# A change to a kernel

A Trainium2 kernel in Tile. Each change is traced through the code before it is run; then its result is given, and at the end why.

## The inputs

From the reference program:

~~~python
kernel_name = 'mk_adj_seq_d4_adj_256_b119c5'
~~~

The reference program's inputs, by name, type and shape:

~~~text
x: float32 [3327, 256]
adj: int32 [3327, 3327]
L0_gnn_Wt: float32 [64, 256]
L0_gnn_bt: float32 [64]
L0_gnn_Wa: float32 [1, 64]
L0_gnn_ba: float32 [1]
L0_gnn_Wp: float32 [256, 64]
L0_gnn_bp: float32 [256]
L0_gnn_gamma: float32 [256]
L0_gnn_beta: float32 [256]
L1_gnn_w_qkv: float32 [256, 768]
L1_gnn_w_proj: float32 [256, 256]
L1_gnn_b_proj: float32 [256]
L1_gnn_w1: float32 [256, 1024]
L1_gnn_b1: float32 [1024]
L1_gnn_w2: float32 [1024, 256]
L1_gnn_b2: float32 [256]
L1_gnn_g1: float32 [256]
L1_gnn_be1: float32 [256]
L1_gnn_g2: float32 [256]
L1_gnn_be2: float32 [256]
L2_gnn_w_qkv: float32 [256, 768]
L2_gnn_w_proj: float32 [256, 256]
L2_gnn_b_proj: float32 [256]
L2_gnn_w1: float32 [256, 1024]
L2_gnn_b1: float32 [1024]
L2_gnn_w2: float32 [1024, 256]
L2_gnn_b2: float32 [256]
L2_gnn_g1: float32 [256]
L2_gnn_be1: float32 [256]
L2_gnn_g2: float32 [256]
L2_gnn_be2: float32 [256]
L3_gnn_w_qkv: float32 [256, 768]
L3_gnn_w_proj: float32 [256, 256]
L3_gnn_b_proj: float32 [256]
L3_gnn_w1: float32 [256, 1024]
L3_gnn_b1: float32 [1024]
L3_gnn_w2: float32 [1024, 256]
L3_gnn_b2: float32 [256]
L3_gnn_g1: float32 [256]
L3_gnn_be1: float32 [256]
L3_gnn_g2: float32 [256]
L3_gnn_be2: float32 [256]
~~~

## The kernel

This version passes the check below. Parts that the changes do not touch are left out, as marked.

~~~python
from contextlib import ExitStack
import concourse.bass as bass
import concourse.tile as tile
from concourse import mybir
from concourse.masks import make_identity
from concourse._compat import with_exitstack
FP = mybir.dt.float32
BF = mybir.dt.bfloat16
I32 = mybir.dt.int32
U32 = mybir.dt.uint32
AF = mybir.ActivationFunctionType
ALU = mybir.AluOpType
AX = mybir.AxisListType
PSUM = bass.MemoryType.PSUM
DRAM = bass.MemoryType.DRAM
P = 128
N = 3327
D = 256
HEADS = 8
HD = D // HEADS
FF = 1024
H0 = 64
LAYERS = (1, 2, 3)
EPS = 1e-5
NEG0 = -9000000000000000.0
NEG = -1e30
SCALE = HD ** -0.5
NB = (N + P - 1) // P
NP = NB * P
LAST = N - (NB - 1) * P
ROWS = [P] * (NB - 1) + [LAST]
GROUPS = [list(range(g, min(g + 4, NB))) for g in range(0, NB, 4)]
FIN = [list(range(a, z)) for a, z in ((0, 4), (4, 8), (8, 12), (12, 16), (16, 20), (20, 23), (23, 25), (25, 26))]
CAPS = [34, 23, 22, 21, 20, 19, 19, 18, 18, 17, 17, 17, 16, 16, 15, 15, 15, 14, 14, 13, 13, 12, 12, 11, 10, 9]
LW = 40
BINS = 64
SEGS = 13
SEGW = 256
CAND = SEGS * 8
NODE = 2 * D + CAND + 1
KVW = 2 * D + 1
SLW = 2 * D + 16
SG = 4
SLOTS = 12
AHEAD = 3
NODES = 4
EARLY = 3
FH = FF // P // 2
ORDER = list(range(NB - 3, -1, -1)) + [NB - 2, NB - 1]
CHUNKS = [ORDER[k:k + 2][::-1] for k in range(0, NB - 2, 2)] + [[NB - 2], [NB - 1]]
@with_exitstack
def kernel_body(ctx: ExitStack, tc: tile.TileContext, ins, out: bass.AP):
    nc = tc.nc
    def wt(L, name):
        return ins[f"L{L}_gnn_{name}"]
    const = ctx.enter_context(tc.tile_pool(name="const", bufs=1))
    dram = ctx.enter_context(tc.tile_pool(name="dram", bufs=1, space=DRAM))
    small = ctx.enter_context(tc.tile_pool(name="small", bufs=4))
    ident = const.tile([P, P], FP, name="ident")
    make_identity(nc, ident)
    ident_bf = const.tile([P, P], BF, name="ident_bf")
    nc.vector.tensor_copy(ident_bf, ident)
    ones = const.tile([P, P], FP, name="ones")
    nc.vector.memset(ones, 1.0)
    zeros_bf = const.tile([1, 2 * P], BF, name="zeros_bf")
    nc.vector.memset(zeros_bf, 0.0)
    mhalf = const.tile([P, 4], FP, name="mhalf")
    nc.vector.memset(mhalf, -0.5)
    kv_dr = {L: dram.tile([NP, KVW if L == 1 else 2 * D], FP, name=f"kv{L}") for L in LAYERS}
    node_dr = dram.tile([NP, NODE], FP, name="node")
    cand_dr = dram.tile([NP, CAND + 1], FP, name="cand")
    q_dr = {L: dram.tile([P, NB, D], FP, name=f"q{L}") for L in LAYERS[1:]}
    perm = const.tile([P, NB], U32, name="perm")
    pv = const.tile([P, 3, 16], FP, name="pv")
    pf = const.tile([P, NB], FP, name="permf")
    lists = ctx.enter_context(tc.tile_pool(name="lists", bufs=1))
    idx = lists.tile([P, NB, LW], U32, name="idx")
    bias = lists.tile([P, NB, LW], FP, name="bias")
    found = lists.tile([P, NB, 2], FP, name="found")
    segb = lists.tile([P, SEGS, 8], FP, name="segb")
    for s in range(SEGS):
        nc.gpsimd.memset(segb[:, s, :], float(s * SEGW))
    wq_pool = ctx.enter_context(tc.tile_pool(name="wq", bufs=1))
    def load_wq(L):
        t = wq_pool.tile([P, 2, 3 * D], FP, tag="wq", name=f"wq{L}")
        nc.sync.dma_start(t, wt(L, "w_qkv").rearrange("(c p) n -> p c n", p=P))
        return t
    brow = const.tile([6, D], FP, name="brow")
    b3 = const.tile([6, 3, D], BF, name="b3")
    bsum = const.tile([3, 6, D], BF, name="bsum")
    ones3 = const.tile([3, P], BF, name="ones3")
    nc.vector.memset(ones3, 1.0)
    def bias_rows():
        for k in range(3):
            nc.vector.tensor_copy(b3[:, k, :], brow)
            if k < 2:
                nc.vector.tensor_sub(brow, brow, b3[:, k, :])
        for k in range(3):
            nc.sync.dma_start(bsum[k:k + 1, :, :], b3[:, k, :])
    def variances(views, name):
        n = len(views)
        mv = small.tile([P, 4, 2], FP, tag="mv", name=f"mv_{name}")
        for j, v in enumerate(views):
            st = small.tile([P, 6], FP, tag="st", name=f"st_{name}_{j}")
            nc.vector.bn_stats(st, v)
            nc.vector.bn_aggr(mv[:, j, :], st)
        r = small.tile([P, 4], FP, tag="rsig", name=f"rsig_{name}")
        nc.vector.tensor_scalar(r[:, :n], mv[:, :n, 1], EPS, None, ALU.add)
        return mv, r
    def powers(r, n):
        nc.gpsimd.tensor_tensor(r[:, :n], r[:, :n], mhalf[:, :n], ALU.pow)
    def moments(views, name):
        mv, r = variances(views, name)
        powers(r, len(views))
        return mv, r
    def normed(pool, views, mv, rs, name):
        n = len(views)
        nm = small.tile([P, 4], FP, tag="nmu", name=f"nmu_{name}")
        nc.vector.scalar_tensor_tensor(nm[:, :n], mv[:, :n, 0], -1.0, rs[:, :n], ALU.mult, ALU.mult)
        xns = []
        for j, v in enumerate(views):
            xn = pool.tile([P, D], FP, tag="xn", name=f"xn_{name}_{j}")
            nc.scalar.activation(xn, v, AF.Identity, bias=nm[:, j:j + 1], scale=rs[:, j:j + 1])
            xns.append(xn)
        return xns
    def turned(psum, dst, xns, gain, shift, name):
        pb = psum(f"pn_{name}").rearrange("p (c r) -> p c r", c=2)
        w = len(xns) * P
        for j, xn in enumerate(xns):
            for c in range(2):
                nc.tensor.transpose(pb[:, c, j * P:(j + 1) * P], xn[:, c * P:(c + 1) * P], ident)
        for c in range(2):
            nc.scalar.activation(dst[:, c, :w], pb[:, c, :w], AF.Identity,
                                 bias=shift[:, c:c + 1], scale=gain[:, c:c + 1])
    def norm_T(pool, psum, dst, views, gain, shift, name):
        mv, rs = moments(views, name)
        for j0 in range(0, len(views), 2):
            js = slice(j0, min(j0 + 2, len(views)))
            xns = normed(pool, views[js], mv[:, js, :], rs[:, js], f"{name}_{j0}")
            turned(psum, dst[:, :, j0 * P:], xns, gain, shift, f"{name}_{j0}")
    def gains(L, k):
        return pv[:, L - 1, 4 * k:4 * k + 2], pv[:, L - 1, 4 * k + 2:4 * k + 4]
    def qkv_rows(pool, psum, wq, hT, L, name):
        pk = psum(f"pk_{name}")
        for c in range(2):
            nc.tensor.matmul(pk, hT[:, c, :], wq[:, c, D:], start=(c == 0), stop=(c == 1))
        kv = pool.tile([P, 2 * D], FP, tag="kv", name=f"kvr_{name}")
        nc.scalar.copy(kv, pk)
        pq = psum(f"pq_{name}")
        for c in range(2):
            nc.tensor.matmul(pq[:, :D], hT[:, c, :], wq[:, c, :D], start=(c == 0), stop=(c == 1))
        q = pool.tile([P, D], FP, tag="qr", name=f"qr_{name}")
        nc.scalar.copy(q, pq[:, :D])
        return kv, q
    nodes_ = {}
    def node_rows(b):
        if b not in nodes_:
            nodes_[b] = lists.tile([P, NODE], FP, tag="node", bufs=NODES, name=f"node_{b}")
        nc.gpsimd.indirect_dma_start(
            out=nodes_[b], out_offset=None, in_=node_dr[:, :],
            in_offset=bass.IndirectOffsetOnAxis(ap=perm[:, b:b + 1], axis=0))
    def node_cand(b):
        nodes_[b] = lists.tile([P, NODE], FP, tag="node", bufs=NODES, name=f"node_{b}")
        nc.gpsimd.indirect_dma_start(
            out=nodes_[b][:, 2 * D:], out_offset=None, in_=cand_dr[:, :],
            in_offset=bass.IndirectOffsetOnAxis(ap=perm[:, b:b + 1], axis=0))
    def node_list(b):
        t = nodes_[b]
        cd = t[:, 2 * D:2 * D + CAND]
        nr = (CAPS[b] + 7) // 8
        w = 8 * nr
        cg = lists.tile([P, CAND], FP, tag="cg", bufs=2, name=f"cg_{b}")
        nc.vector.scalar_tensor_tensor(cg, cd, 0.0, segb.rearrange("p s k -> p (s k)"), ALU.is_gt, ALU.mult)
        nc.vector.tensor_add(cg, cg, cd)
        ls = lists.tile([P, LW], FP, tag="ls", bufs=2, name=f"ls_{b}")
        for k in range(nr):
            nc.vector.max(out=ls[:, 8 * k:8 * k + 8], in_=cg)
            if k < nr - 1:
                nc.vector.match_replace(out=cg, in_to_replace=ls[:, 8 * k:8 * k + 8], in_values=cg, imm_value=0.0)
        em = lists.tile([P, LW], FP, tag="em", bufs=2, name=f"em_{b}")
        own = lists.tile([P, 1], FP, tag="own", bufs=1, name=f"own_{b}")
        nc.vector.tensor_scalar(em[:, :w], ls[:, :w], 0.5, None, ALU.is_lt)
        nc.vector.tensor_scalar(own, pf[:, b:b + 1], 1.0, None, ALU.add)
        nc.vector.scalar_tensor_tensor(ls[:, :w], em[:, :w], own, ls[:, :w], ALU.mult, ALU.add)
        nc.vector.tensor_scalar(idx[:, b, :w], ls[:, :w], -1.0, None, ALU.add)
        nc.vector.tensor_scalar(bias[:, b, :w], em[:, :w], NEG, None, ALU.mult)
        nc.vector.tensor_reduce(found[:, b, 0:1], em[:, :w], AX.X, ALU.add)
        nc.scalar.copy(found[:, b, 1:2], t[:, 2 * D + CAND:])
    with ExitStack() as st, tc.manual_schedule():
        l0 = st.enter_context(tc.tile_pool(name="l0", bufs=1))
        l0w = st.enter_context(tc.tile_pool(name="l0w", bufs=2))
        ps_t = st.enter_context(tc.tile_pool(name="ps_t", bufs=2, space=PSUM))
        ps_a = st.enter_context(tc.tile_pool(name="ps_a", bufs=2, space=PSUM))
        ps_g = st.enter_context(tc.tile_pool(name="ps_g", bufs=4, space=PSUM))
        def big(name):
            return ps_g.tile([P, 512], FP, tag="g", name=name)
        x0 = l0.tile([P, NB, D], FP, name="x0")
        wt_raw = l0.tile([H0, D], FP, name="wt_raw")
        nc.scalar.dma_start(wt_raw, ins["L0_gnn_Wt"])
        wp_raw = l0.tile([P, 2, H0], FP, name="wp_raw")
        nc.scalar.dma_start(wp_raw, ins["L0_gnn_Wp"].rearrange("(c p) h -> p c h", p=P))
        nrow = 3 * D + 2 * H0 + 1
        row = l0w.tile([1, nrow], FP, tag="aT", bufs=3, name="row")
        o = 0
        for name, n in (("gamma", D), ("beta", D), ("bp", D), ("bt", H0), ("Wa", H0), ("ba", 1)):
            src = ins[f"L0_gnn_{name}"]
            nc.scalar.dma_start(row[:, o:o + n], src if len(src.shape) == 2 else src[None, :])
            o += n
        nc.vector.memset(x0[96:P, NB - 1, :], 0.0)
        for g, blocks in enumerate(GROUPS):
            full = [i for i in blocks if ROWS[i] == P]
            nc.sync.dma_start(x0[:, full[0]:full[0] + len(full), :],
                              ins["x"][full[0] * P:(full[-1] + 1) * P, :].rearrange("(k p) d -> p k d", p=P))
        for p0, p1 in ((0, 112), (112, LAST)):
            nc.sync.dma_start(x0[p0:p1, NB - 1, :], ins["x"][(NB - 1) * P + p0:(NB - 1) * P + p1, :])
        a32s, abfs = {}, {}
        def load(i):
            a32s[i] = l0w.tile([P, N], I32, tag="a32", bufs=3, name=f"a32_{i}")
            r = ROWS[i]
            for p0, p1 in (((0, P),) if r == P else ((0, 112), (112, r))):
                nc.sync.dma_start(a32s[i][p0:p1], ins["adj"][i * P + p0:i * P + p1, :])
        def cast(i):
            r = ROWS[i]
            abfs[i] = l0w.tile([P, NP], BF, tag="abf", bufs=3, name=f"abf_{i}")
            nc.gpsimd.memset(abfs[i][:, N:], 0.0)
            if r < P:
                nc.gpsimd.memset(abfs[i][96:P, :], 0.0)
            nc.scalar.copy(abfs[i][:r, :N], a32s.pop(i)[:r])
        load(0)
        load(1)
        load(2)
        cols = l0.tile([P, P], FP, name="cols")
        nc.vector.memset(cols, 0.0)
        for L in LAYERS:
            o = 16 * (L - 1)
            for k, name in ((0, "g1"), (2, "be1"), (4, "g2"), (6, "be2"), (8, "b1")):
                n = wt(L, name).shape[0] // P
                nc.sync.dma_start(cols[o + k:o + k + n, :], wt(L, name).rearrange("(c p) -> c p", p=P))
        for L in LAYERS:
            for k, name in enumerate(("b_proj", "b2")):
                r = 2 * (L - 1) + k
                nc.sync.dma_start(brow[r:r + 1, :], wt(L, name)[None, :])
        wq1 = load_wq(1)
        it_i = l0.tile([P, P], I32, name="it_i")
        nc.gpsimd.iota(it_i, pattern=[[1, P]], base=0, channel_multiplier=0)
        it = l0.tile([P, P], FP, name="it")
        nc.vector.tensor_copy(it, it_i)
        pid_i = l0.tile([P, 1], I32, name="pid_i")
        nc.gpsimd.iota(pid_i, pattern=[[0, 1]], base=0, channel_multiplier=1)
        pid = l0.tile([P, 1], FP, name="pid")
        nc.vector.tensor_copy(pid, pid_i)
        tri = l0.tile([P, P], BF, name="tri")
        nc.vector.tensor_scalar(tri, it, pid, None, ALU.is_gt)
        low = l0.tile([BINS, BINS], FP, name="low")
        nc.vector.tensor_scalar(low, it[:BINS, :BINS], pid[:BINS], None, ALU.is_lt)
        ones_bf = l0.tile([P, P], BF, name="ones_bf")
        nc.vector.memset(ones_bf, 1.0)
        num = l0.tile([P, SEGS, SEGW], BF, name="num")
        nc.gpsimd.iota(num[:, 0, :], pattern=[[1, SEGW]], base=1, channel_multiplier=0,
                       allow_small_or_imprecise_dtypes=True)
        for s in range(1, SEGS):
            nc.gpsimd.tensor_copy(num[:, s, :], num[:, 0, :])
        oh = l0.tile([P, NB, BINS], BF, name="oh")
        r1 = l0.tile([P, NB], FP, name="r1")
        seen = l0.tile([P, BINS], BF, name="seen")
        nc.gpsimd.memset(seen, 0.0)
        wtT = l0.tile([P, 2, H0], FP, name="wtT")
        wpT = l0.tile([H0, D], FP, name="wpT")
        for c in range(2):
            pt = big(f"pt_w{c}")
            nc.tensor.transpose(pt[:, :H0], wt_raw[:, c * P:(c + 1) * P], ident[:H0, :H0])
            nc.tensor.transpose(pt[:H0, P:2 * P], wp_raw[:, c, :], ident)
            nc.vector.tensor_copy(wtT[:, c, :], pt[:, :H0])
            nc.vector.tensor_copy(wpT[:, c * P:(c + 1) * P], pt[:H0, P:2 * P])
        rowb = l0.tile([P, nrow], FP, name="rowb")
        for c0 in range(0, nrow, 512):
            cw = min(512, nrow - c0)
            pb = big(f"pb_row{c0}")
            nc.tensor.matmul(pb[:, :cw], ones[0:1, :], row[:, c0:c0 + cw], start=True, stop=True)
            nc.scalar.copy(rowb[:, c0:c0 + cw], pb[:, :cw])
        gam_b, bet_b, bp_b = (rowb[:, k * D:(k + 1) * D] for k in range(3))
        bt_b = rowb[:, 3 * D:3 * D + H0]
        wa_b = rowb[:, 3 * D + H0:3 * D + 2 * H0]
        ba_b = rowb[:, nrow - 1:nrow]
        h_sb = l0w.tile([P, NB, H0], FP, tag="aT", bufs=3, name="h_sb")
        rest = l0w.tile([P, NB, H0], FP, tag="aT", bufs=3, name="h_rest")
        hs = l0.tile([P, NB, 3 * H0 + 1], BF, name="hs")
        nc.vector.memset(hs[:, :, 3 * H0:], 1.0)
        PAIRS = [list(range(b, b + 2)) for b in range(0, NB, 2)]
        xTs = {}
        def x_turned(m):
            xTs[m] = l0w.tile([P, 2, 2 * P], FP, tag="hT0", name=f"xT_{m}")
            pb = big(f"px_{m}").rearrange("p (c r) -> p c r", c=2)
            for j, i in enumerate(PAIRS[m]):
                for c in range(2):
                    nc.tensor.transpose(pb[:, c, j * P:(j + 1) * P], x0[:, i, c * P:(c + 1) * P], ident)
            nc.scalar.copy(xTs[m], pb)
        def h_rows(m):
            xT = xTs.pop(m)
            ph = big(f"ph_{m}")
            for j in range(2):
                for c in range(2):
                    nc.tensor.matmul(ph[:, j * H0:(j + 1) * H0], xT[:, c, j * P:(j + 1) * P],
                                     wtT[:, c, :], start=(c == 0), stop=(c == 1))
            bs = slice(2 * m, 2 * m + 2)
            nc.vector.tensor_add(h_sb[:, bs, :], ph[:, :2 * H0].rearrange("p (b h) -> p b h", b=2),
                                 bt_b[:, None, :].to_broadcast([P, 2, H0]))
            if m % 2 == 0 and m < len(PAIRS) - 1:
                return
            bs = slice(2 * m - 2 * (m % 2), 2 * m + 2)
            nc.vector.tensor_copy(hs[:, bs, :H0], h_sb[:, bs])
            nc.vector.tensor_sub(rest[:, bs], h_sb[:, bs], hs[:, bs, :H0])
            nc.vector.tensor_copy(hs[:, bs, H0:2 * H0], rest[:, bs])
            nc.vector.tensor_sub(rest[:, bs], rest[:, bs], hs[:, bs, H0:2 * H0])
            nc.vector.tensor_copy(hs[:, bs, 2 * H0:3 * H0], rest[:, bs])
        for m in range(len(PAIRS)):
            x_turned(m)
            if m:
                h_rows(m - 1)
        cast(0)
        h_rows(len(PAIRS) - 1)
        load(3)
        cast(1)
        allb = [P, NB, H0]
        nc.vector.tensor_mul(rest, h_sb, wa_b[:, None, :].to_broadcast(allb))
        s = l0.tile([P, NB], FP, name="s")
        nc.vector.tensor_reduce(s, rest, AX.X, ALU.add)
        nc.vector.tensor_scalar(s, s, ba_b, None, ALU.add)
        nc.vector.scalar_tensor_tensor(s, s, 0.2, s, ALU.mult, ALU.max)
        ph = big("phsum")
        for i in range(NB):
            r = ROWS[i]
            nc.tensor.matmul(ph[:, :H0], ones[:r, :], h_sb[:r, i, :], start=(i == 0), stop=(i == NB - 1))
        hsum = l0.tile([P, H0], FP, name="hsum")
        nc.scalar.copy(hsum, ph[:, :H0])
        accs = {}
        paT = {}
        def finish(f):
            blocks = FIN[f]
            n = len(blocks)
            b0 = blocks[0]
            acc = accs.pop(f)
            def sv(name):
                t = l0w.tile([P, 4], FP, tag=name, name=f"{name}_{f}")
                return t[:, :n]
            dc = small.tile([P, 4], FP, tag="dc", name=f"dc_{f}")
            nc.vector.tensor_scalar(dc[:, :n], acc[:, :n, 3 * H0], float(BINS - 1), None, ALU.min)
            o = oh[:, b0:b0 + n, :]
            nc.vector.tensor_tensor(o, it[:, None, :BINS].to_broadcast([P, n, BINS]),
                                    dc[:, :n, None].to_broadcast([P, n, BINS]), ALU.is_equal)
            deg = acc[:, :n, 3 * H0]
            sg = s[:, b0:b0 + n]
            non, ga, fa, m1, m0, tt, mx, z = (
# ... lines 354 to 368 left out
            hn = l0w.tile([P, 4, H0], FP, tag="hn", name=f"hn_{f}")[:, :n]
            nc.vector.tensor_add(hn, acc[:, :n, :H0], acc[:, :n, H0:2 * H0])
            nc.vector.tensor_add(hn, hn, acc[:, :n, 2 * H0:3 * H0])
            pc = big(f"pc_{f}").rearrange("p (b d) -> p b d", d=BINS)
            for j in range(n):
# ... lines 374 to 380 left out
            t = l0w.tile([P, 4, BINS], FP, tag="t3", name=f"cnt_{f}")
# ... lines 382 to 390 left out
            t3 = l0w.tile([P, 4, H0], FP, tag="t3", name=f"t3_{f}")[:, :n]
# ... lines 392 to 395 left out
            yield
            pt = big(f"ptn_{f}")
            for j in range(n):
                nc.tensor.transpose(pt[:H0, j * P:(j + 1) * P], hn[:, j, :], ident)
            yield
            nT = l0w.tile([H0, 4 * P], FP, tag="nT", bufs=1, name=f"nT_{f}")
            nc.scalar.copy(nT[:, :n * P], pt[:H0, :n * P])
            yield
            pps = []
            for j0 in range(0, n, 2):
                m = min(2, n - j0)
                ps = big(f"pp_{f}_{j0}").rearrange("p (b d) -> p b d", d=D)
                for j in range(j0, j0 + m):
                    nc.tensor.matmul(ps[:, j - j0, :], nT[:, j * P:(j + 1) * P], wpT, start=True, stop=True)
                pps.append((j0, m, ps))
            yield
            for j0, m, ps in pps:
# ... lines 413 to 419 left out
            nm = small.tile([P, 4], FP, tag="nmu", name=f"nm0_{f}")
            nc.vector.scalar_tensor_tensor(nm[:, :n], mv[:, :n, 0], -1.0, rs[:, :n], ALU.mult, ALU.mult)
            for j, xi in enumerate(views):
                nc.scalar.activation(xi, xi, AF.Identity, bias=nm[:, j:j + 1], scale=rs[:, j:j + 1])
            for j0 in range(0, n, 2):
# ... lines 425 to 430 left out
            for i in blocks:
                nc.sync.dma_start(node_dr[i * P:(i + 1) * P, :D], x0[:, i, :])
            yield
            for j0 in range(0, n, 2):
                js = slice(j0, min(j0 + 2, n))
                xns = normed(l0w, views[js], mv[:, js, :], rs[:, js], f"q1_{f}_{j0}")
                yield
                hT = l0w.tile([P, 2, 2 * P], FP, tag="hT0", name=f"hT0_{f}_{j0}")
                turned(big, hT, xns, *gains(1, 0), f"q1_{f}_{j0}")
                yield
                for j in range(len(xns)):
                    i = b0 + j0 + j
                    kv, q = qkv_rows(l0w, big, wq1, hT[:, :, j * P:(j + 1) * P], 1, f"1_{i}")
                    rs_ = slice(i * P, (i + 1) * P)
                    nc.sync.dma_start(kv_dr[1][rs_, :2 * D], kv)
                    nc.sync.dma_start(node_dr[rs_, D:2 * D], q)
                    yield
        def order():
            pc = big("pc_tot")
            nc.tensor.matmul(pc[:BINS, :P], seen, ones_bf, start=True, stop=True)
            cnt = l0.tile([BINS, P], FP, name="cntc")
            nc.vector.tensor_copy(cnt, pc[:BINS, :P])
            pb = big("pc_base")
            nc.tensor.matmul(pb[:, :BINS], cnt, low, start=True, stop=True)
            base = l0.tile([P, BINS], FP, name="base")
            nc.vector.tensor_copy(base, pb[:, :BINS])
            rest = l0w.tile([P, NB, BINS], FP, tag="aT", bufs=3, name="o_base")
            nc.vector.tensor_mul(rest, oh, base[:, None, :].to_broadcast([P, NB, BINS]))
            rank = l0.tile([P, NB], FP, name="rank")
            nc.vector.tensor_reduce(rank, rest, AX.X, ALU.add)
            nc.vector.tensor_add(rank, rank, r1)
            nc.sync.dma_start(kv_dr[1][:, 2 * D:KVW].rearrange("(k p) o -> p (k o)", p=P), rank)
            yield
            rk_i = l0.tile([P, 2, NB], I32, name="rk_i")
            nc.vector.tensor_copy(rk_i[:, 0, :], rank)
            nc.vector.tensor_scalar(rk_i[:, 1, :], rk_i[:, 0, :], 7, None, ALU.arith_shift_right)
            nc.vector.tensor_scalar(rk_i[:, 0, :], rk_i[:, 0, :], P - 1, None, ALU.bitwise_and)
            rk = l0.tile([P, 2, NB], FP, name="rk")
            nc.vector.tensor_copy(rk, rk_i)
            one_hi = l0.tile([P, NB, NB], BF, name="one_hi")
            nc.vector.tensor_tensor(one_hi, rk[:, 1, :, None].to_broadcast([P, NB, NB]),
                                    it[:, None, :NB].to_broadcast([P, NB, NB]), ALU.is_equal)
            ids = l0.tile([P, NB, 2, NB], BF, name="ids")
            nc.vector.tensor_scalar(ids[:, :, 0, :], one_hi, pid, None, ALU.mult)
            nc.vector.tensor_tensor(ids[:, :, 1, :], one_hi, it[:, :NB, None].to_broadcast([P, NB, NB]), ALU.mult)
            yield
            one_lo = l0w.tile([P, NB, P], BF, tag="aT", bufs=3, name="one_lo")
            pp = big("pp_perm")
            half = NB // 2
            for k0 in range(0, NB, half):
                bs = slice(k0, k0 + half)
                nc.vector.tensor_tensor(one_lo[:, bs], rk[:, 0, bs, None].to_broadcast([P, half, P]),
                                        it[:, None, :].to_broadcast([P, half, P]), ALU.is_equal)
                for k in range(k0, k0 + half):
                    nc.tensor.matmul(pp[:, :2 * NB], one_lo[:, k, :], ids[:, k, :, :].rearrange("p a b -> p (a b)"),
                                     start=(k == 0), stop=(k == NB - 1))
                yield
            lo_sb = l0.tile([P, 2, NB], FP, name="lo_sb")
            nc.vector.tensor_copy(lo_sb, pp[:, :2 * NB].rearrange("p (a b) -> p a b", a=2))
            nc.vector.scalar_tensor_tensor(pf, lo_sb[:, 1, :], float(P), lo_sb[:, 0, :], ALU.mult, ALU.add)
            nc.vector.tensor_copy(perm, pf)
            for b in ORDER[:EARLY]:
                node_cand(b)
            yield
            yield
            for b in ORDER[:EARLY]:
                node_list(b)
                yield
        under = []
        def steps(k):
            for _ in range(k):
                for e in list(under):
                    if next(e, 0) == 0:
                        under.remove(e)
        aTs, cands = {}, {}
        last_of = {b[-1]: f for f, b in enumerate(FIN)}
        first_of = {b[0]: f for f, b in enumerate(FIN)}
        in_fin = {i: (f, j) for f, b in enumerate(FIN) for j, i in enumerate(b)}
        def gains_in():
            pt = big("pt_cols")
            nc.tensor.transpose(pt[:, :P], cols, ident)
            nc.vector.tensor_copy(pv, pt[:, :48].rearrange("p (l k) -> p l k", l=3))
        for i in range(NB + 1):
            if i < NB:
                aTs[i] = l0w.tile([P, NB, P], BF, tag="aT", bufs=3, name=f"aT_{i}")
            if i:
                pa = ps_a.tile([P, 512], FP, tag="acc", name=f"pa_{i - 1}")
                ab3 = abfs.pop(i - 1).rearrange("p (s c) -> p s c", s=SEGS)
                cand = l0w.tile([P, CAND + 1], FP, tag="cand", name=f"cand_{i - 1}")
            for part, k0 in enumerate(range(0, NB, 8)):
                kn = min(8, NB - k0)
                if i < NB:
                    pt = ps_t.tile([P, 8, P], BF, tag="pt", name=f"pt_{i}_{k0}")
                    for m in range(kn):
                        nc.tensor.transpose(pt[:, m, :], abfs[i][:, (k0 + m) * P:(k0 + m + 1) * P], ident_bf)
                    nc.scalar.activation(aTs[i][:, k0:k0 + kn, :], pt[:, :kn, :], AF.Sign)
                if part == 1:
                    if 0 < i < NB - 1:
                        cast(i + 1)
                    if i + 3 < NB and i:
                        load(i + 3)
                    if i == 0:
                        gains_in()
                    if i == 1:
                        bias_rows()
                if i:
                    for k in range(k0, k0 + kn):
                        nc.tensor.matmul(pa[:, :3 * H0 + 1], aTs[i - 1][:, k, :], hs[:, k, :],
                                         start=(k == 0), stop=(k == NB - 1))
                    if part == 0:
                        nc.vector.tensor_mul(ab3, ab3, num)
                    for m in range(*((0, 2), (2, 6), (6, 10), (10, SEGS))[part]):
                        nc.vector.max(out=cand[:, 8 * m:8 * m + 8], in_=ab3[:, m, :])
                steps(1)
            if i:
                f, j = in_fin[i - 1]
                if j == 0:
                    accs[f] = l0w.tile([P, 4, 3 * H0 + 1], FP, tag="acc", name=f"acc_{f}")
                nc.scalar.copy(accs[f][:, j, :], pa[:, :3 * H0 + 1])
                nc.scalar.copy(cand[:, CAND:], accs[f][:, j, 3 * H0:])
                nc.sync.dma_start(cand_dr[(i - 1) * P:i * P, :], cand)
                nc.sync.dma_start(node_dr[(i - 1) * P:i * P, 2 * D:], cand)
                if i - 1 in last_of:
                    under.append(finish(last_of[i - 1]))
        steps(1)
        under.append(order())
        while under:
            steps(1)
    with ExitStack() as st:
        keep = st.enter_context(tc.tile_pool(name="keep", bufs=1))
        wts = st.enter_context(tc.tile_pool(name="wts", bufs=1))
        work = st.enter_context(tc.tile_pool(name="work", bufs=2))
        slots = st.enter_context(tc.tile_pool(name="slots", bufs=SLOTS))
        ps_g = st.enter_context(tc.tile_pool(name="ps2_g", bufs=4, space=PSUM))
        ps_o = st.enter_context(tc.tile_pool(name="ps2_o", bufs=2, space=PSUM))
        ps_q = st.enter_context(tc.tile_pool(name="ps2_q", bufs=2, space=PSUM))
        def gen(name):
            return ps_g.tile([P, 512], FP, tag="g", name=name)
        x_sb = keep.tile([P, NB, D], FP, name="x_sb")
        def node_x(b):
            nc.scalar.copy(x_sb[:, b, :], nodes_[b][:, :D])
        def load_weights(L):
            w = {}
            for name, c, n in (("w_proj", 2, D), ("w1", 2, FF), ("w2", 8, D)):
                w[name] = wts.tile([P, c, n], FP, tag=name, name=f"{name}_{L}")
                nc.sync.dma_start(w[name], wt(L, name).rearrange("(c p) n -> p c n", p=P))
            return w
        def tail(L, w, wqn, blocks, oT):
            n = len(blocks)
            b0 = blocks[0]
            tag = f"{L}_{b0}"
# ... lines 582 to 586 left out
            for j in range(n):
                for c in range(2):
                    nc.tensor.matmul(pp[:, j, :], oT[:, c, j * P:(j + 1) * P], w["w_proj"][:, c, :],
                                     start=False, stop=(c == 1 and j == n - 1))
            yield 1
            nc.vector.tensor_add(xi, xi, pp[:, :n, :])
# ... lines 593 to 598 left out
            fT = work.tile([P, 2, 2 * P], FP, tag="fT", name=f"fT_{tag}")
            turned(gen, fT, xns, *gains(L, 1), f"f{tag}")
            yield 1
            pd = None
            while hidden:
                yield 1
            hidden.append(tag)
            for h in range(2):
                gT = work.tile([P, FH, 2 * P], FP, tag="gT", name=f"gT_{tag}_{h}")
# ... lines 608 to 623 left out
                for j in range(n):
                    for f in range(FH):
                        nc.tensor.matmul(pd[:, j, :], gT[:, f, j * P:(j + 1) * P], w["w2"][:, h * FH + f, :],
                                         start=False, stop=(h == 1 and f == FH - 1 and j == n - 1))
                if h == 0:
                    yield 1
# ... lines 630 to 646 left out
            hT = work.tile([P, 2, 2 * P], FP, tag="fT", name=f"hT_{tag}")
            turned(gen, hT, xns, *gains(L + 1, 0), f"h{tag}")
            yield 1
            for j, b in enumerate(blocks):
                kv, q = qkv_rows(work, gen, wqn, hT[:, :, j * P:(j + 1) * P], L + 1, f"{L + 1}_{b}")
                nc.sync.dma_start(kv_dr[L + 1][b * P:(b + 1) * P, :], kv)
# ... lines 653 to 655 left out
        def cuts(b):
            n = -(-CAPS[b] // SG)
            at = [CAPS[b] * k // n for k in range(n + 1)]
            return list(zip(at[:-1], at[1:]))
        class Attend:
            def __init__(self, L, b):
                self.L, self.b, self.tag, self.S = L, b, f"{L}_{b}", CAPS[b]
                self.cuts = cuts(b)
                self.tiles = []
                self.vdone = 0
            def load_q(self):
                if self.L == LAYERS[0]:
                    self.q = nodes_[self.b][:, D:2 * D]
                else:
                    self.q = work.tile([P, D], FP, tag="q", bufs=3, name=f"q_{self.tag}")
                    nc.sync.dma_start(self.q, q_dr[self.L][:, self.b, :])
            def place_q(self):
                self.qp = ps_q.tile([P, 512], FP, tag="qp", name=f"qp_{self.tag}")
                nc.scalar.copy(self.qp[:, :D], self.q)
            def gather(self, g):
                a, z = self.cuts[g]
                t = slots.tile([P, SG, SLW], FP, tag="slot", name=f"sl_{self.tag}_{g}")
                w = KVW if self.L == LAYERS[0] else 2 * D
                for k in range(a, z):
                    nc.gpsimd.indirect_dma_start(
                        out=t[:, k - a, :w], out_offset=None, in_=kv_dr[self.L][:, :],
                        in_offset=bass.IndirectOffsetOnAxis(ap=idx[:, self.b, k:k + 1], axis=0))
                self.tiles.append(t)
            def scores(self, g):
                a, z = self.cuts[g]
                n = z - a
                if g == 0:
                    self.sc = work.tile([P, LW, HEADS], FP, tag="sc", name=f"sc_{self.tag}")
                if self.L == LAYERS[0]:
                    nc.scalar.copy(idx[:, self.b, a:z], self.tiles[g][:, :n, 2 * D])
                kq = self.tiles[g][:, :n, :D]
                nc.vector.tensor_mul(kq, kq, self.qp[:, None, :D].to_broadcast([P, n, D]))
                nc.vector.tensor_reduce(self.sc[:, a:z, :],
                                        kq.rearrange("p s (h d) -> p s h d", h=HEADS), AX.X, ALU.add)
            def exps(self):
                S = self.S
                scs = self.sc[:, :S, :]
                nc.vector.tensor_add(scs, scs, bias[:, self.b, :S, None].to_broadcast([P, S, HEADS]))
                mx = work.tile([P, HEADS], FP, tag="mx", name=f"mx_{self.tag}")
                nc.vector.tensor_reduce(mx, scs.rearrange("p s h -> p h s"), AX.X, ALU.max)
                nc.vector.tensor_sub(scs, scs, mx[:, None, :].to_broadcast([P, S, HEADS]))
                nc.scalar.activation(scs, scs, AF.Exp, scale=SCALE)
            def shares(self):
                S = self.S
                scs = self.sc[:, :S, :]
                sm = work.tile([P, HEADS], FP, tag="sm", name=f"sm_{self.tag}")
                nc.vector.tensor_reduce(sm, scs.rearrange("p s h -> p h s"), AX.X, ALU.add)
                nc.vector.reciprocal(sm, sm)
                self.pw = self.qp[:, :LW * HEADS].rearrange("p (s h) -> p s h", h=HEADS)
                nc.vector.tensor_mul(self.pw[:, :S, :], scs, sm[:, None, :].to_broadcast([P, S, HEADS]))
                self.po = ps_o.tile([P, 2, P], FP, tag="po", name=f"po_{self.tag}")
                nc.tensor.matmul(self.po.rearrange("p c r -> p (c r)"), zeros_bf[:, :P], zeros_bf,
                                 start=True, stop=False)
            def values(self, oT, j):
# ... lines 715 to 720 left out
                for k in range(n):
                    for c in range(2):
                        nc.tensor.matmul(self.po[:, c, :], t[:, k, D + c * P:D + (c + 1) * P], ident,
                                         is_transpose=True, start=False,
                                         stop=(a + k == self.S - 1 and c == 1))
                self.vdone += 1
                if self.vdone < len(self.cuts):
                    return False
                nc.scalar.copy(oT[:, :, j * P:(j + 1) * P], self.po)
                return True
        place = {b: (m, j) for m, blocks in enumerate(CHUNKS) for j, b in enumerate(blocks)}
        tails = []
        hidden = []
        def turn():
            for e in list(tails):
                e[0] -= 1
                if e[0] <= 0:
                    e[0] = next(e[1], None)
                    if e[0] is None:
                        tails.remove(e)
        def layer(L):
            w = load_weights(L)
            wqn = load_wq(L + 1) if L < LAYERS[-1] else None
            att = [Attend(L, b) for b in ORDER]
            todo = [(a, g) for a in att for g in range(len(a.cuts))]
            turns = len(todo)
            held = 0
            sent = 0
            oTs = {}
            left = [len(c) for c in CHUNKS]
            first = L == LAYERS[0]
            if first:
# ... lines 753 to 759 left out
            def part(a):
                m, j = place[a.b]
                if m not in oTs:
                    oTs[m] = work.tile([P, 2, 2 * P], FP, tag="oT", name=f"oT_{L}_{m}")
                if a.values(oTs[m], j):
                    left[m] -= 1
                    if not left[m]:
                        tails.append([1, tail(L, w, wqn, CHUNKS[m], oTs.pop(m))])
            now = 0
            for k, a in enumerate(att):
                n = len(a.cuts)
                if k + 2 < NB:
                    att[k + 2].load_q()
                for g in range(n):
                    if first and g == 0:
                        if k + EARLY < NB:
                            node_rows(ORDER[k + EARLY])
                        if EARLY <= k + 2 < NB:
                            node_list(ORDER[k + 2])
                            node_x(ORDER[k + 2])
                    while sent < turns and held < SLOTS and sent - now <= AHEAD:
                        todo[sent][0].gather(todo[sent][1])
                        sent += 1
# ... lines 783 to 787 left out
                    if before is not None:
                        if g == 0:
                            before.shares()
                        goal = -(-len(before.cuts) * (g + 1) // max(n - 1, 1))
                        while before.vdone < min(goal, len(before.cuts)):
                            part(before)
                            held -= 1
                            if before.vdone == len(before.cuts) and k + 1 < NB:
                                att[k + 1].place_q()
                    elif g == n - 1:
# ... lines 798 to 800 left out
            before.shares()
            while before.vdone < len(before.cuts):
                part(before)
                turn()
            while tails:
                turn()
        with tc.manual_schedule():
            for L in LAYERS:
                layer(L)
        capr = keep.tile([P, 3, NB], FP, name="capr")
        for m, c in enumerate(CAPS):
            nc.gpsimd.memset(capr[:, 0, m:m + 1], float(c))
            nc.gpsimd.memset(capr[:, 2, m:m + 1], float((c + 7) // 8 * 8))
        nc.gpsimd.memset(capr[:, 1, :], 1.0)
        pad = keep.tile([P, 1], FP, name="pad")
        nc.vector.tensor_scalar(pad, pf[:, NB - 1:], float(N), None, ALU.is_lt)
        nc.vector.tensor_copy(capr[:, 1, NB - 1:], pad)
        f1 = keep.tile([P, NB], FP, name="f1")
        f2 = keep.tile([P, NB], FP, name="f2")
# ... lines 820 to 826 left out
        fl = keep.tile([P, 2], FP, name="fl")
# ... lines 828 to 830 left out
        flag = const.tile([1, 1], I32, name="flag")
        nc.vector.tensor_scalar(flag, pfl[0:1, 0:1], 0.5, None, ALU.is_gt)
    general(tc, nc, ins, out, node_dr, flag, const, dram, ident, ones3, mhalf, pv, bsum)
def general(tc, nc, ins, out, node_dr, flag, const, dram, ident, ones3, mhalf, pv, bsum):
    fv = nc.values_load(flag[0:1, 0:1], min_val=0, max_val=1)
    adjp = dram.tile([NP, NP], I32, name="adjp")
    xg = dram.tile([NP, D], FP, name="xg")
    kTg = dram.tile([2, P, NP], FP, name="kTg")
    qTg = dram.tile([2, P, NP], FP, name="qTg")
    vg = dram.tile([NP, D], FP, name="vg")
    with tc.If(fv != 0), ExitStack() as st:
        gk = st.enter_context(tc.tile_pool(name="gk", bufs=1))
        gw = st.enter_context(tc.tile_pool(name="gw", bufs=1))
        ps = st.enter_context(tc.tile_pool(name="gps", bufs=2, space=PSUM))
        zero = gk.tile([P, NB], I32, name="zero")
# ... lines 846 to 848 left out
        nc.sync.dma_start(adjp[N:NP, :].rearrange("a (k p) -> p (a k)", p=P), zero)
        nc.sync.dma_start(xg[:, :], node_dr[:, :D])
        def norm(x, gain, shift, dst):
            s6 = gw.tile([P, 6], FP, tag="s6", name="s6")
            mv = gw.tile([P, 2], FP, tag="gmv", name="gmv")
            rs = gw.tile([P, 1], FP, tag="grs", name="grs")
# ... lines 855 to 858 left out
            xn = gw.tile([P, D], FP, tag="gxn", name="gxn")
            nc.vector.tensor_scalar(xn, x, mv[:, 0:1], rs, ALU.subtract, ALU.mult)
            pt = ps.tile([P, 512], FP, tag="a", name="gpt")
            for c in range(2):
                nc.tensor.transpose(pt[:, c * P:(c + 1) * P], xn[:, c * P:(c + 1) * P], ident)
                nc.scalar.activation(dst[:, c, :], pt[:, c * P:(c + 1) * P], AF.Identity,
                                     bias=shift[:, c:c + 1], scale=gain[:, c:c + 1])
        for L in LAYERS:
            wq, wp, w1, w2 = (gk.tile([P, c, n], FP, tag=name, name=f"g{name}{L}") for name, c, n in (
# ... lines 868 to 871 left out
            with tc.For_i(0, NP, P) as r0:
                x = gw.tile([P, D], FP, tag="gx", name="gx")
                nc.sync.dma_start(x, xg[bass.ds(r0, P), :])
                hT = gw.tile([P, 2, P], FP, tag="ghT", name="ghT")
                norm(x, pv[:, l, 0:2], pv[:, l, 2:4], hT)
                for which, dst in ((0, qTg), (1, kTg)):
                    for m in range(2):
                        pq = ps.tile([P, 512], FP, tag="b", name="gpq")
# ... lines 880 to 883 left out
                        t = gw.tile([P, P], FP, tag="gt", name="gt")
                        nc.vector.tensor_copy(t, pq[:, :P])
                        nc.sync.dma_start(dst[m, :, bass.ds(r0, P)], t)
                pq = ps.tile([P, 512], FP, tag="b", name="gpv")
                for c in range(2):
                    nc.tensor.matmul(pq[:, :D], hT[:, c, :], wq[:, c, 2 * D:], start=(c == 0), stop=(c == 1))
                t = gw.tile([P, D], FP, tag="gt2", name="gt2")
                nc.vector.tensor_copy(t, pq[:, :D])
                nc.sync.dma_start(vg[bass.ds(r0, P), :], t)
            kT = gk.tile([P, 2, NP], FP, tag="gkT", name=f"gkT{L}")
            for m in range(2):
                nc.sync.dma_start(kT[:, m, :], kTg[m, :, :])
            v = gk.tile([P, NB, D], FP, tag="gv", name=f"gv{L}")
            nc.sync.dma_start(v, vg.rearrange("(k p) d -> p k d", p=P))
            with tc.For_i(0, NP, P) as r0:
                ai = gw.tile([P, NP], I32, tag="gai", name="gai")
                nc.sync.dma_start(ai, adjp[bass.ds(r0, P), :])
                bi = gw.tile([P, NP], FP, tag="gbi", name="gbi")
                nc.vector.tensor_scalar(bi, ai, 0, NEG, ALU.is_equal, ALU.mult)
                x = gw.tile([P, D], FP, tag="gx", name="gx2")
                nc.sync.dma_start(x, xg[bass.ds(r0, P), :])
                qT = gw.tile([P, 2, P], FP, tag="gqT", name="gqT")
                for m in range(2):
                    nc.sync.dma_start(qT[:, m, :], qTg[m, :, bass.ds(r0, P)])
                o = gw.tile([P, D], FP, tag="go", name="go")
                for h in range(HEADS):
                    hg, p0 = h // 4, h % 4 * HD
                    sc = gw.tile([P, NP], FP, tag="gsc", name="gsc")
                    for c0 in range(0, NP, 512):
                        cw = min(512, NP - c0)
                        pq = ps.tile([P, 512], FP, tag="b", name="gps_s")
# ... lines 915 to 917 left out
                    mx = gw.tile([P, 1], FP, tag="gmx", name="gmx")
# ... lines 919 to 921 left out
                    sm = gw.tile([P, 1], FP, tag="gsm", name="gsm")
                    nc.vector.tensor_reduce(sm, sc, AX.X, ALU.add)
                    nc.vector.reciprocal(sm, sm)
                    po = ps.tile([P, 512], FP, tag="c", name="gpo")
                    for k0 in range(0, NB, 4):
                        kn = min(4, NB - k0)
                        pt = ps.tile([P, 512], FP, tag="a", name="gpe")
# ... lines 929 to 931 left out
                        eT = gw.tile([P, 512], FP, tag="geT", name="geT")
# ... lines 933 to 938 left out
                pt = ps.tile([P, 512], FP, tag="a", name="gpt2")
                for c in range(2):
                    nc.tensor.transpose(pt[:, c * P:(c + 1) * P], o[:, c * P:(c + 1) * P], ident)
                oT = gw.tile([P, 2 * P], FP, tag="goT", name="goT")
                nc.vector.tensor_copy(oT, pt[:, :2 * P])
                pp = ps.tile([P, 512], FP, tag="b", name="gpp")
# ... lines 945 to 948 left out
                fT = gw.tile([P, 2, P], FP, tag="ghT", name="gfT")
                norm(x, pv[:, l, 4:6], pv[:, l, 6:8], fT)
                gT = gw.tile([P, FF // P, P], FP, tag="ggT", name="ggT")
                for f in range(FF // P):
                    pu = ps.tile([P, 512], FP, tag="b", name="gpu")
# ... lines 954 to 957 left out
                pd = ps.tile([P, 512], FP, tag="c", name="gpd")
# ... lines 959 to 965 left out
_LN = ["w_qkv", "w_proj", "b_proj", "w1", "b1", "w2", "b2", "g1", "be1", "g2", "be2"]
_INS = ["x", "adj"] + [f"L0_gnn_{n}" for n in _L0] + [f"L{i}_gnn_{n}" for i in (1, 2, 3) for n in _LN]
def kernel(**inputs):
# ... lines 969 to 975 left out
    for name in _INS:
        a = _np.ascontiguousarray(inputs[name])
        arrays[f"in_{name}_dram"] = a
        ins[name] = nc.dram_tensor(f"in_{name}_dram", a.shape, _mybir.dt.from_np(a.dtype), kind="ExternalInput").ap()
    out = nc.dram_tensor("out_0_dram", (N, D), _mybir.dt.float32, kind="ExternalOutput").ap()
# ... lines 981 to 985 left out
~~~

## The check

Each version is built for the chip and then run in the instruction-level simulator with its race detector on. The run must end, and the outputs must be finite and agree with the reference within bounds. A version can fail by a data race, a semaphore race, a deadlock, NaN or inf, wrong values, a read of memory that it has not written, or a refusal by the build. The simulator fills memory that was never written with NaN and refuses most reads of bytes that still belong to an earlier tile. Tile gives a tile its slot at its first write; tiles of one tag take their slots in the order in which the code first writes them, while other ready work may be reordered; a deadlock over slots is found when the kernel is built.

## Change 1, to the kernel above

~~~diff
--- before.py
+++ after.py
@@ -186,7 +186,7 @@
         nc.vector.tensor_scalar(bias[:, b, :w], em[:, :w], NEG, None, ALU.mult)
         nc.vector.tensor_reduce(found[:, b, 0:1], em[:, :w], AX.X, ALU.add)
         nc.scalar.copy(found[:, b, 1:2], t[:, 2 * D + CAND:])
-    with ExitStack() as st, tc.manual_schedule():
+    with ExitStack() as st:
         l0 = st.enter_context(tc.tile_pool(name="l0", bufs=1))
         l0w = st.enter_context(tc.tile_pool(name="l0w", bufs=2))
         ps_t = st.enter_context(tc.tile_pool(name="ps_t", bufs=2, space=PSUM))
@@ -315,12 +315,7 @@
             nc.vector.tensor_copy(hs[:, bs, 2 * H0:3 * H0], rest[:, bs])
         for m in range(len(PAIRS)):
             x_turned(m)
-            if m:
-                h_rows(m - 1)
-        cast(0)
-        h_rows(len(PAIRS) - 1)
-        load(3)
-        cast(1)
+            h_rows(m)
         allb = [P, NB, H0]
         nc.vector.tensor_mul(rest, h_sb, wa_b[:, None, :].to_broadcast(allb))
         s = l0.tile([P, NB], FP, name="s")
@@ -510,49 +505,43 @@
             pt = big("pt_cols")
             nc.tensor.transpose(pt[:, :P], cols, ident)
             nc.vector.tensor_copy(pv, pt[:, :48].rearrange("p (l k) -> p l k", l=3))
-        for i in range(NB + 1):
-            if i < NB:
-                aTs[i] = l0w.tile([P, NB, P], BF, tag="aT", bufs=3, name=f"aT_{i}")
-            if i:
-                pa = ps_a.tile([P, 512], FP, tag="acc", name=f"pa_{i - 1}")
-                ab3 = abfs.pop(i - 1).rearrange("p (s c) -> p s c", s=SEGS)
-                cand = l0w.tile([P, CAND + 1], FP, tag="cand", name=f"cand_{i - 1}")
-            for part, k0 in enumerate(range(0, NB, 8)):
+        gains_in()
+        bias_rows()
+        for i in range(NB):
+            if i > 2:
+                load(i)
+            cast(i)
+            abf = abfs.pop(i)
+            aT = l0w.tile([P, NB, P], BF, tag="aT", bufs=3, name=f"aT_{i}")
+            for k0 in range(0, NB, 8):
                 kn = min(8, NB - k0)
-                if i < NB:
-                    pt = ps_t.tile([P, 8, P], BF, tag="pt", name=f"pt_{i}_{k0}")
-                    for m in range(kn):
-                        nc.tensor.transpose(pt[:, m, :], abfs[i][:, (k0 + m) * P:(k0 + m + 1) * P], ident_bf)
-                    nc.scalar.activation(aTs[i][:, k0:k0 + kn, :], pt[:, :kn, :], AF.Sign)
-                if part == 1:
-                    if 0 < i < NB - 1:
-                        cast(i + 1)
-                    if i + 3 < NB and i:
-                        load(i + 3)
-                    if i == 0:
-                        gains_in()
-                    if i == 1:
-                        bias_rows()
-                if i:
-                    for k in range(k0, k0 + kn):
-                        nc.tensor.matmul(pa[:, :3 * H0 + 1], aTs[i - 1][:, k, :], hs[:, k, :],
-                                         start=(k == 0), stop=(k == NB - 1))
-                    if part == 0:
-                        nc.vector.tensor_mul(ab3, ab3, num)
-                    for m in range(*((0, 2), (2, 6), (6, 10), (10, SEGS))[part]):
-                        nc.vector.max(out=cand[:, 8 * m:8 * m + 8], in_=ab3[:, m, :])
-                steps(1)
-            if i:
-                f, j = in_fin[i - 1]
-                if j == 0:
-                    accs[f] = l0w.tile([P, 4, 3 * H0 + 1], FP, tag="acc", name=f"acc_{f}")
-                nc.scalar.copy(accs[f][:, j, :], pa[:, :3 * H0 + 1])
-                nc.scalar.copy(cand[:, CAND:], accs[f][:, j, 3 * H0:])
-                nc.sync.dma_start(cand_dr[(i - 1) * P:i * P, :], cand)
-                nc.sync.dma_start(node_dr[(i - 1) * P:i * P, 2 * D:], cand)
-                if i - 1 in last_of:
-                    under.append(finish(last_of[i - 1]))
-        steps(1)
+                pt = ps_t.tile([P, 8, P], BF, tag="pt", name=f"pt_{i}_{k0}")
+                for m in range(kn):
+                    nc.tensor.transpose(pt[:, m, :], abf[:, (k0 + m) * P:(k0 + m + 1) * P], ident_bf)
+                nc.scalar.activation(aT[:, k0:k0 + kn, :], pt[:, :kn, :], AF.Sign)
+            pa = ps_a.tile([P, 512], FP, tag="acc", name=f"pa_{i}")
+            for k in range(NB):
+                nc.tensor.matmul(pa[:, :3 * H0 + 1], aT[:, k, :], hs[:, k, :],
+                                 start=(k == 0), stop=(k == NB - 1))
+            cand = l0w.tile([P, CAND + 1], FP, tag="cand", name=f"cand_{i}")
+            ab3 = abf.rearrange("p (s c) -> p s c", s=SEGS)
+            nc.vector.tensor_mul(ab3, ab3, num)
+            for m in range(SEGS):
+                nc.vector.max(out=cand[:, 8 * m:8 * m + 8], in_=ab3[:, m, :])
+            f, j = in_fin[i]
+            if j == 0:
+                accs[f] = l0w.tile([P, 4, 3 * H0 + 1], FP, tag="acc", name=f"acc_{f}")
+            nc.scalar.copy(accs[f][:, j, :], pa[:, :3 * H0 + 1])
+            nc.scalar.copy(cand[:, CAND:], accs[f][:, j, 3 * H0:])
+            nc.sync.dma_start(cand_dr[i * P:(i + 1) * P, :], cand)
+            nc.sync.dma_start(node_dr[i * P:(i + 1) * P, 2 * D:], cand)
+            if i in last_of:
+                under.append(finish(last_of[i]))
+                if i < FIN[-3][-1]:
+                    while under:
+                        steps(1)
+                else:
+                    next(under[-1])
         under.append(order())
         while under:
             steps(1)
~~~

### Trace

1. The diff, hunk by hunk.
- Hunk 1: `tc.manual_schedule()` leaves the first block. This touches the ordering of every instruction in pools l0, l0w, ps_t, ps_a and ps_g.
- Hunk 2: `h_rows(m)` follows `x_turned(m)` directly. `cast(0)`, `load(3)` and `cast(1)` leave this place. Tags "hT0", "g", "a32" and "abf" are touched.
- Hunk 3a: `gains_in()` and `bias_rows()` move in front of the loop (pv, brow, b3, bsum, one "g" tile).
- Hunk 3b: the loop runs i = 0..25 unskewed: load, cast, transposes, matmuls, maxes, copies, DMAs (tags "a32", "abf", "aT", "pt", ps_a "acc", l0w "acc", "cand").
- Hunk 3c: the per-part `steps(1)` calls go. `finish` is drained for i < `FIN[-3][-1]`, and otherwise advanced once by `next`.

2. Hunk 1. No hand-written wait goes with the removed context, and the block holds no semaphore call. Tile derives order from tile accesses. Do the DRAM round trips stay ordered? `cand_dr`, `node_dr` and `kv_dr` are tiles of the `dram` pool. `node_cand` reads `in_=cand_dr[:, :]` inside `order()`, traced after all 26 `nc.sync.dma_start(cand_dr[i * P:(i + 1) * P, :], cand)`. Every read follows its writes in the trace.

3. Hunk 2, m = 0..12. With m = 0, even and below 12, h_sb[:, 0:2] is written and the function returns. With m = 1, `bs` = slice(0, 4). With m = 12, `m < len(PAIRS) - 1` is false and `bs` = slice(24, 26). All 26 blocks of hs are filled. `xTs.pop(m)` finds the key just set, and xT_m and ph_m are read within the same trip, so their slots are freed in that trip.

4. Tag "a32", 3 slots. a32_0..2 are loaded early. `load(3)` now comes at i = 3 and needs the slot of a32_0, freed by `nc.scalar.copy(abfs[i][:r, :N], a32s.pop(i)[:r])` at i = 0. At i = 25, r = 3327 − 3200 = 127, and the load is split into (0,112) and (112,127). Each index 0..25 is loaded once and cast once.

5. Tag "abf". `cast` writes columns N: by memset, rows 96:128 by memset for i = 25, and [:r, :N] by the copy, so the tile is fully written. NP = 3328 = 13 × 256 matches SEGS × SEGW. The in-place `tensor_mul(ab3, ab3, num)` is traced after all 26 transposes of abf, so the transposes read raw adjacency and the multiply waits on them as a write after read.

6. Tag "aT", 3 slots: row, h_sb, rest, then aT_0. row is released after the `pb_row` matmuls. rest is released after `tensor_reduce(s, rest, ...)`, and h_sb after the phsum matmuls. All of these precede the loop and depend on nothing in it. Inside the loop each aT_i dies at its own k = 25 matmul. o_base and one_lo come after aT_25, so no cycle forms here.

7. PSUM in the loop. k0 = 0, 8, 16, 24 give kn = 8, 8, 8, 2. pt is 8 × 128 × 2 B = 2048 B, one bank, and is read by the Sign activation before reuse. pa takes 193 columns with `start=(k == 0)`. The Trainium skill, "PSUM — Partial Sum Buffer", states that the first-matmul flag clears bits only in the bank holding the output, and the transposes write ps_t banks. The group in pa is therefore undisturbed. Banks remain 2 + 2 + 4 = 8.

8. Moved calls. `gains_in` reads cols, which was memset and DMA-filled earlier, and writes pv before any `turned(..., *gains(1, 0), ...)`. `bias_rows` reads brow rows 0..5, all loaded earlier. Its three `bsum` DMAs wait on VectorE copies that precede the loop.

9. Hunk 3c with numbers. `FIN[-3]` = [20, 21, 22][..] needs care: FIN has eight entries, index 5 = (20,23), 6 = (23,25), 7 = (25,26), so `FIN[-3][-1]` = 22. Groups 0..4 end at i = 3, 7, 11, 15, 19 and are drained whole. Groups 5, 6 and 7 end at i = 22, 24, 25 and each run only to the first `yield`. `steps` removes a generator when `next(e, 0) == 0`. A bare yield gives None, so only exhaustion removes it.

10. Lines 354–368, 374–380, 382–390, 392–395 and 413–430 of `finish` are left out; they are not guessed at, including whether a yield stands there.

11. Does `order()` see complete counts? `under` = [f5, f6, f7, order]. Each finish has passed its first yield, and each takes another step before order's first segment reads seen, oh and r1. In the passing code f7 had one `steps(1)` and then a second step ahead of order. The change gives f7 the same two advances, and the printed `o = oh[...]` write lies in the first segment. The counts are traced before order reads them.

12. Three finishes now run in lockstep. Can a two-slot tag hold three live tiles? Take "hn": `l0w` has bufs=2 and `hn = l0w.tile([P, 4, H0], FP, tag="hn", ...)` names no other count. It is first written by `tensor_add(hn, acc..., ...)`. No printed yield precedes that line, and its printed last reader, `nc.tensor.transpose(pt[:H0, ...], hn[:, j, :], ident)`, stands after the yield. So hn_5 (i = 22) and hn_6 (i = 24) are live when hn_7 is written at i = 25. hn_7 needs the slot of hn_5, whose release depends on the ptn_5 transposes, traced later.

13. Could reordering run ptn_5 early, now that the manual schedule is gone? Its data, hn_5, is ready. It needs a "g" slot, and tiles of one tag are first written in code order. The code order is pc_5, pc_6, pc_7, ptn_5. So ptn_5 waits for the first write of pc_7. Whether that write depends on hn_7 lies in lines 374–380. By its shape (`d=BINS`) pc counts from oh, which is written before hn_7, so this cycle probably stays open.

14. The later lockstep on "g", 4 slots, and "nT", `bufs=1`. One round writes ptn_5, ptn_6, ptn_7; pc_tot and pc_base are read at once. The next round copies nT_5, nT_6 and nT_7. nT_6 needs the single slot, freed by the pp_5 matmuls of the following round. With n = 3, pp_5_0 and pp_5_2 are two "g" tiles. ptn_6 and ptn_7 stay held, since their readers are the blocked copies. ptn_5 is freed by nT_5, leaving, once pp_perm is read by the lo_sb copy, two free slots, exactly enough for pp_5_0 and pp_5_2. nT_5 is then released and nT_6 frees ptn_6. pp_6_0 takes that slot, nT_7 follows and frees ptn_7 for pp_7_0. With reordering this passes.

15. Later rounds. "xn" in l0w has 2 slots: f5 writes two tiles, then f6 two more before f5's `turned`, then f7 one. f5's `turned` needs pn_5, a "g" tile in code order after pp_7_0, and the tile hT0_5_0. Neither depends on xn_6, so xn_5 is released by reordered work. pn_6 and pn_7 follow alike. For "hT0", 2 slots, hT_7 waits for hT_5, whose readers are `qkv_rows` for blocks 20 and 21. Those write pk_20 under tag "g", in code order after pn_7. The transposes of pn_7 do not need hT_7, so pn_7 is written and held as one slot. pk_20 and pq_20 use the others. The second block's pk_21 comes one round later, after f7's pk_25 if the three are aligned. pk_25's first write is `matmul(pk, hT[:, c, :], ...)` reading hT_7. So pk_21 waits on pk_25, pk_25 waits on hT_7, and hT_7 waits for a slot. hT_5 is held until pk_21, and hT_6 until pk_24, which also follows pk_25. The cycle closes on printed lines.

16. Weighing. All three generators advance once by `next` and then once per round, and up to the first `turned` the printed yields do not depend on n, so they are aligned. The cycle of step 15 follows from two "hT0" slots and the code order of "g" writes, on every schedule, and it ranks above the possible hn cycle. Data and PSUM checks close. Forecast: a slot deadlock found at build.

Verdict before the run: it deadlocks (chance of passing: 14 in 100).

### Result

The version deadlocked.

~~~text
DeadlockException: Deadlock detected!
Tile hT0_7_0_4147 (needed by I-4151, InstActivation from kernel.py::133) is waiting for a slot of tag 'hT0' of pool 'l0w' (bufs=2); all of that tag's slots are held by hT0_5_0_4131, hT0_6_0_4139.
Tile wq2_4270 (needed by I-4271, InstDMACopy from kernel.py::86) is waiting for a slot of tag 'wq' of pool 'wq' (bufs=1); all of that tag's slots are held by wq1_180.
If the tiles on a line above must be live at the same time, raise bufs= for their tag or give some of them another tag.
  line 970, in kernel: with _tile.TileContext(nc) as tc:
~~~

## Trying a fix

Step 15 found this cycle: `hT0_7_0` waits while `hT0_5_0` and `hT0_6_0` hold both slots; `wq2` waits because `wq1` is still read there. At most two finishes may overlap. Draining group 5 at i = 22 supplies that without more SBUF.

~~~diff
--- before.py
+++ after.py
@@ -538,5 +538,5 @@
             if i in last_of:
                 under.append(finish(last_of[i]))
-                if i < FIN[-3][-1]:
+                if i <= FIN[-3][-1]:
                     while under:
                         steps(1)
~~~

Groups 0 to 5 now drain whole, so `hT0_6_0` and `hT0_7_0` have both slots to themselves. `pk_24` still follows `pk_25`, but `pk_25` no longer waits for a slot. The two "hn" tiles fit as well; "nT" and "xn" free through `pp_6_0` and `pn_6`, and `pp_perm` leaves three "g" slots. The left-out lines of `finish`, or a fault that the deadlock hid, remain the risk; a pass is likely. Chance of passing: 85 in 100.

The patched version passed the check.

The run confirms that draining group 5 at i = 22 cures the fault for the check; that `pk_25` closes it was not tested alone, and the patched version was not run on a chip. It gives up group 5's interleaving with groups 6 and 7. "At most two finishes may overlap" is too strong: before the change three could be open, staggered; the limit is two live "hT0" tiles.

## Why change 1 failed

The rule that decides is the check's: tiles of one tag get their slots in the code's order of first writes, so a third tile in a two-slot tag waits until one of the first two is released, and the build deadlocks when the last readers of both must come after work that needs the third tile. Before the change, `steps(1)` ran four times per loop trip, so groups that end in different trips stood at different yields and did not reach `hT0` in the same round.

On a chip. The build stops while the instructions are being ordered, so no program exists and nothing reaches a chip.

The trace in hindsight. Step 15 decided it, on the count of step 9 (three generators left open). One detail is false: step 10 lists lines 413–430 as left out, but only 413–419 and 425–430 are; the five lines between them are printed. The forecast did not depend on it.

The alignment in step 16 rested on left-out lines of `finish` adding no yield that depends on n; the even spacing of the ids 4131, 4139 and 4147 agrees with it. Step 11 also rested on left-out lines. Step 13 guessed that `pc` does not depend on hn_7; the message names no "hn" wait, nor "nT" or "xn" from steps 14 and 15. The possible "hn" cycle needs three live tiles, and the patched version has at most two at that stage.

To carry over. When a change alters how generators are interleaved or drained, count the tiles of each tag that the open generators hold at once, whether they stand at one yield or at several, and compare that count with the tag's bufs. Then check whether a held tile's last reader must first write a tile of another tag that comes, in code order, after work needing the waiting tile.
